# Second block's convolved q: transposes through PSUM replaced by a DRAM round trip into channel-major rows, with the counts and waits around it

A Trainium2 kernel in raw Bass, reviewed for correctness before it was run.

## The reference

~~~python
import numpy as np
import jax
import jax.numpy as jnp
def _softmax(x, axis=-1):
    return jax.nn.softmax(x, axis=axis)
def _gelu(x):
    return jax.nn.gelu(x, approximate=True)
def _silu(x):
    return jax.nn.silu(x)
def _sigmoid(x):
    return jax.nn.sigmoid(x)
def _layernorm(x, axis=-1, eps=1e-05):
    m = jnp.mean(x, axis=axis, keepdims=True)
    v = jnp.var(x, axis=axis, keepdims=True)
    return (x - m) / jnp.sqrt(v + eps)
def _scatter_add(tgt, idx, src, axis=0):
    return tgt.at[idx].add(src)
def _segment_sum(src, seg, n):
    return jax.ops.segment_sum(src, seg, n)
kernel_name = 'mk_conv_preact_d2_conv_nchw512_r4_0d3fc5'
def setup_inputs(seed: int=0):
    np.random.seed(seed)
    _w = jnp.asarray
    def _rec_inputs():
        import jax
        import jax.numpy as jnp
        _gk = jax.random.key(seed)
        x = -0.000125 + 0.9999 * jax.random.normal(jax.random.fold_in(_gk, 1), (16, 128, 16, 16), jnp.float32)
        return x
    x = _rec_inputs()
    def _L0_conv_setup():
        import jax, jax.numpy as jnp
        import numpy as np
        B, DIM, H, W = (16, 128, 16, 16)
        HEADS, DH = (8, 16)
        INNER = HEADS * DH
        EPS = 1e-05
        def chan_ln(x, g):
            mean = jnp.mean(x, axis=1, keepdims=True)
            var = jnp.var(x, axis=1, keepdims=True)
            return (x - mean) * jax.lax.rsqrt(var + EPS) * g[None, :, None, None]
        def depthwise3x3(x, w):
            return jax.lax.conv_general_dilated(x, w, window_strides=(1, 1), padding='SAME', feature_group_count=x.shape[1], dimension_numbers=('NCHW', 'OIHW', 'NCHW'))
        key = jax.random.key(seed)
        ks = jax.random.split(key, 8)
        def w(k, shape, scale=0.05):
            return jax.random.normal(k, shape, dtype=jnp.float32) * scale
        return {'fmap': jax.random.normal(ks[0], (B, DIM, H, W), dtype=jnp.float32), 'g_norm': jnp.ones((DIM,), jnp.float32), 'q_w1': w(ks[1], (INNER, DIM)), 'q_dw': w(ks[2], (INNER, 1, 3, 3)), 'k_w1': w(ks[3], (INNER, DIM)), 'k_dw': w(ks[4], (INNER, 1, 3, 3)), 'v_w1': w(ks[5], (INNER, DIM)), 'v_dw': w(ks[6], (INNER, 1, 3, 3)), 'out_w': w(ks[7], (DIM, INNER)), 'g_out': jnp.ones((DIM,), jnp.float32)}
    _L0_conv_all = _L0_conv_setup()
    _L0_conv_in = {k: v for k, v in _L0_conv_all.items() if k in ('g_norm', 'q_w1', 'q_dw', 'k_w1', 'k_dw', 'v_w1', 'v_dw', 'out_w', 'g_out')}
    del _L0_conv_all
    def _L1_conv_setup():
        import jax, jax.numpy as jnp
        from jax import lax
        import numpy as np
        DIM = 8
        BN_EPS = 1e-05
        ATT_EPS = 1e-15
        key = jax.random.key(seed)
        ks = jax.random.split(key, 6)
        B, C, H, W = (2, 128, 32, 32)
        total_dim = 128
        c3 = 3 * total_dim
        x = jax.random.normal(ks[0], (B, C, H, W), dtype=jnp.float32)
        w_qkv = jax.random.normal(ks[1], (c3, C), dtype=jnp.float32) * 0.02
        w_dw = jax.random.normal(ks[2], (c3, 1, 5, 5), dtype=jnp.float32) * 0.05
        w_pw = jax.random.normal(ks[3], (c3, 8, 1, 1), dtype=jnp.float32) * 0.1
        w_proj = jax.random.normal(ks[4], (128, 2 * total_dim), dtype=jnp.float32) * 0.02
        bn_gamma = jnp.ones((128,), jnp.float32)
        bn_beta = jnp.zeros((128,), jnp.float32)
        bn_mean = jnp.zeros((128,), jnp.float32)
        bn_var = jnp.ones((128,), jnp.float32)
        return {'x': x, 'w_qkv': w_qkv, 'w_dw': w_dw, 'w_pw': w_pw, 'w_proj': w_proj, 'bn_gamma': bn_gamma, 'bn_beta': bn_beta, 'bn_mean': bn_mean, 'bn_var': bn_var}
    _L1_conv_all = _L1_conv_setup()
    _L1_conv_in = {k: v for k, v in _L1_conv_all.items() if k in ('w_qkv', 'w_dw', 'w_pw', 'w_proj', 'bn_gamma', 'bn_beta', 'bn_mean', 'bn_var')}
    del _L1_conv_all
    return {'x': x, 'L0_conv_g_norm': _L0_conv_in['g_norm'], 'L0_conv_q_w1': _L0_conv_in['q_w1'], 'L0_conv_q_dw': _L0_conv_in['q_dw'], 'L0_conv_k_w1': _L0_conv_in['k_w1'], 'L0_conv_k_dw': _L0_conv_in['k_dw'], 'L0_conv_v_w1': _L0_conv_in['v_w1'], 'L0_conv_v_dw': _L0_conv_in['v_dw'], 'L0_conv_out_w': _L0_conv_in['out_w'], 'L0_conv_g_out': _L0_conv_in['g_out'], 'L1_conv_w_qkv': _L1_conv_in['w_qkv'], 'L1_conv_w_dw': _L1_conv_in['w_dw'], 'L1_conv_w_pw': _L1_conv_in['w_pw'], 'L1_conv_w_proj': _L1_conv_in['w_proj'], 'L1_conv_bn_gamma': _L1_conv_in['bn_gamma'], 'L1_conv_bn_beta': _L1_conv_in['bn_beta'], 'L1_conv_bn_mean': _L1_conv_in['bn_mean'], 'L1_conv_bn_var': _L1_conv_in['bn_var']}
def reference(x, L0_conv_g_norm, L0_conv_q_w1, L0_conv_q_dw, L0_conv_k_w1, L0_conv_k_dw, L0_conv_v_w1, L0_conv_v_dw, L0_conv_out_w, L0_conv_g_out, L1_conv_w_qkv, L1_conv_w_dw, L1_conv_w_pw, L1_conv_w_proj, L1_conv_bn_gamma, L1_conv_bn_beta, L1_conv_bn_mean, L1_conv_bn_var):
    import jax
    import jax.numpy as jnp
    def _L0_conv_ref(fmap, g_norm, q_w1, q_dw, k_w1, k_dw, v_w1, v_dw, out_w, g_out):
        import jax, jax.numpy as jnp
        import numpy as np
        B, DIM, H, W = (16, 128, 16, 16)
        HEADS, DH = (8, 16)
        INNER = HEADS * DH
        EPS = 1e-05
        def chan_ln(x, g):
            mean = jnp.mean(x, axis=1, keepdims=True)
            var = jnp.var(x, axis=1, keepdims=True)
            return (x - mean) * jax.lax.rsqrt(var + EPS) * g[None, :, None, None]
        def depthwise3x3(x, w):
            return jax.lax.conv_general_dilated(x, w, window_strides=(1, 1), padding='SAME', feature_group_count=x.shape[1], dimension_numbers=('NCHW', 'OIHW', 'NCHW'))
        scale = DH ** (-0.5)
        x = chan_ln(fmap, g_norm)
        def proj(w1, dw):
            t = jnp.einsum('bcxy,oc->boxy', x, w1)
            return depthwise3x3(t, dw)
        q, k, v = (proj(q_w1, q_dw), proj(k_w1, k_dw), proj(v_w1, v_dw))
        def split_heads(t):
            b = t.shape[0]
            t = t.reshape(b, HEADS, DH, H * W)
            return t.transpose(0, 1, 3, 2).reshape(b * HEADS, H * W, DH)
        q, k, v = map(split_heads, (q, k, v))
        q = jax.nn.softmax(q, axis=-1) * scale
        k = jax.nn.softmax(k, axis=-2)
        ctx = jnp.einsum('bnd,bne->bde', k, v)
        out = jnp.einsum('bnd,bde->bne', q, ctx)
        out = out.reshape(B, HEADS, H * W, DH).transpose(0, 1, 3, 2)
        out = out.reshape(B, INNER, H, W)
        out = jax.nn.silu(out)
        out = jnp.einsum('bcxy,oc->boxy', out, out_w)
        return chan_ln(out, g_out)
    def _L1_conv_ref(x, w_qkv, w_dw, w_pw, w_proj, bn_gamma, bn_beta, bn_mean, bn_var):
        import jax, jax.numpy as jnp
        from jax import lax
        import numpy as np
        DIM = 8
        BN_EPS = 1e-05
        ATT_EPS = 1e-15
        B, C, H, W = x.shape
        dn = ('NCHW', 'OIHW', 'NCHW')
        qkv = jnp.einsum('bchw,oc->bohw', x, w_qkv)
        y = lax.conv_general_dilated(qkv, w_dw, (1, 1), [(2, 2), (2, 2)], feature_group_count=w_dw.shape[0], dimension_numbers=dn)
        y = lax.conv_general_dilated(y, w_pw, (1, 1), [(0, 0), (0, 0)], feature_group_count=w_pw.shape[0] // w_pw.shape[1], dimension_numbers=dn)
        mqkv = jnp.concatenate([qkv, y], axis=1)
        N = H * W
        mqkv = mqkv.reshape(B, -1, 3 * DIM, N)
        q = jax.nn.relu(mqkv[:, :, :DIM])
        k = jax.nn.relu(mqkv[:, :, DIM:2 * DIM])
        v = mqkv[:, :, 2 * DIM:]
        v = jnp.pad(v, ((0, 0), (0, 0), (0, 1), (0, 0)), constant_values=1.0)
        vk = jnp.einsum('bhdn,bhen->bhde', v, k)
        out = jnp.einsum('bhde,bhen->bhdn', vk, q)
        out = out[:, :, :-1] / (out[:, :, -1:] + ATT_EPS)
        out = out.reshape(B, -1, H, W)
        out = jnp.einsum('bchw,oc->bohw', out, w_proj)
        inv = bn_gamma / jnp.sqrt(bn_var + BN_EPS)
        out = out * inv[None, :, None, None] + (bn_beta - bn_mean * inv)[None, :, None, None]
        return out
    def _gn(v, G=32, eps=1e-05):
        B_, C_, H_, W_ = v.shape
        g = v.reshape(B_, G, C_ // G, H_, W_)
        m = jnp.mean(g, axis=(2, 3, 4), keepdims=True)
        s = jnp.var(g, axis=(2, 3, 4), keepdims=True)
        return ((g - m) / jnp.sqrt(s + eps)).reshape(v.shape)
    def _ln_c(v, eps=1e-06):
        m = jnp.mean(v, axis=1, keepdims=True)
        s = jnp.var(v, axis=1, keepdims=True)
        return (v - m) / jnp.sqrt(s + eps)
    def _ln_t(v, eps=1e-05):
        m = jnp.mean(v, axis=-1, keepdims=True)
        s = jnp.var(v, axis=-1, keepdims=True)
        return (v - m) / jnp.sqrt(s + eps)
    def _to_tokens(v):
        B_, C_, H_, W_ = v.shape
        return v.reshape(B_, C_, H_ * W_).transpose(0, 2, 1)
    def _from_tokens(t, like):
        B_, C_, H_, W_ = like.shape
        return t.transpose(0, 2, 1).reshape(B_, C_, H_, W_)
    x = x + _L0_conv_ref(_gn(x), L0_conv_g_norm, L0_conv_q_w1, L0_conv_q_dw, L0_conv_k_w1, L0_conv_k_dw, L0_conv_v_w1, L0_conv_v_dw, L0_conv_out_w, L0_conv_g_out)
    x = x + _L1_conv_ref(_gn(x), L1_conv_w_qkv, L1_conv_w_dw, L1_conv_w_pw, L1_conv_w_proj, L1_conv_bn_gamma, L1_conv_bn_beta, L1_conv_bn_mean, L1_conv_bn_var)
    return x
_drawn_inputs = setup_inputs
def setup_inputs(seed=0):
    import zlib
    import numpy as np
    out = dict(_drawn_inputs(seed))
    spreads = {'L0_conv_g_norm': (1.0, 0.6),
     'L0_conv_g_out': (1.0, 0.6),
     'L1_conv_bn_gamma': (1.0, 0.6),
     'L1_conv_bn_beta': (0.0, 0.338),
     'L1_conv_bn_mean': (0.0, 0.1),
     'L1_conv_bn_var': (1.0, 0.6)}
    factors = {'L0_conv_q_w1': 8.0,
     'L0_conv_q_dw': 8.0,
     'L0_conv_k_w1': 8.0,
     'L0_conv_k_dw': 8.0,
     'L1_conv_w_qkv': 7.312,
     'L1_conv_w_dw': 8.0,
     'L1_conv_w_pw': 8.0,
     'L1_conv_w_proj': 7.686}
    for name, (base, spread) in spreads.items():
        noise = np.random.default_rng([zlib.crc32(name.encode()), seed]).standard_normal(out[name].shape)
        drawn = base * np.exp(spread * noise) if base else spread * noise
        out[name] = jnp.asarray(drawn.astype(out[name].dtype))
    for name, factor in factors.items():
        out[name] = (out[name] * factor).astype(out[name].dtype)
    return out
~~~

## The kernel before

This version passed the check below.

Parts that the change does not touch are left out, as marked.

~~~python
from contextlib import ExitStack
import concourse.bass as bass
from concourse import mybir
F32 = mybir.dt.float32
F32R = mybir.dt.float32r
I32 = mybir.dt.int32
ALU = mybir.AluOpType
ACT = mybir.ActivationFunctionType
AX = mybir.AxisListType
P = 128
C = 128
B, HH, WW = 16, 16, 16
NPOS = HH * WW
PAIRS = B // 2
PC = 2 * NPOS
XL, XH = 4, 4
CG = 8
NG = 3 * C // CG
GT = C // CG
NQ = 4
QC = C // NQ
NS = NG // 2
TS = GT // 2
HC = C // 2
UC = NS * CG
US = 256
CHUNK = 8
NC = NS // CHUNK
XQ = 4
QN = B * HH // XQ
GR = (0, 0), (0, 1), (1, 0), (1, 1)
VARIANT = 1, 0, 0, 2
HD0 = 16
HD1 = 8
NH1 = C // HD1
K0, K1 = 3, 5
PITCH = 8
PAD = 16
FRONT1 = 11
X_BANKS = 0, 1, 3
SETS_AHEAD = 2
SINGLE_SETS = 2
ROW_QUAD = 0, 1, 3, 2
GN1 = ((0, 2, 8), (2, 5, 10), (5, 8, 13))
KV_AT = 320
TSLOTS = 4
EPS = 1e-5
ATT_EPS = 1e-15
RSQRT_MAGIC = 1595932665.0
N0, N1 = -0.703952253, 0.703952253 * 2.38924456
H0, H1, H2 = 0.375, -1.25, 1.875
def conv_blocks_kernel(nc, x, g_norm, q_w1, q_dw, k_w1, k_dw, v_w1, v_dw, out_w, g_out,
                       w_qkv, w_dw, w_pw, w_proj, bn_gamma, bn_beta, bn_mean, bn_var, out):
    ctx = ExitStack()
    with ctx:
        def sb(name, shape, dt=F32):
            return ctx.enter_context(nc.sbuf_tensor(name, shape, dt))
        def sem(name):
            return ctx.enter_context(nc.semaphore(name))
        xin = sb("xin", [P, B * NPOS])
        half0 = xin[:, :].rearrange("p (i n) -> p i n", i=PAIRS)
        xres = sb("xres", [P, PAIRS, PC])
        cpos0 = sb("cpos0", [P, PAIRS * XL * C])
        tband = sb("tband", [P, TSLOTS, K1 * 3 * QC])
        taps = sb("taps", [P, NS * K1 * PITCH])
        ring_v = sb("ring_v", [P, 2, 2, XL * NQ, QC + 1])
        ctxm = sb("ctxm", [P, 2, 2, C + NH1])
        n0, n1 = (2 * PAD + NG * ks * PITCH for ks in (K0, K1))
        zrow0 = cpos0[0:CG, 0:n0]
        zrow1 = xres[0:CG].rearrange("p i n -> p (i n)")[:, 0:n1]
        dwst1 = cpos0[0:CG, n0:n0 + NG * K1 * K1]
        dwst0 = cpos0[0:CG, n0 + NG * K1 * K1:n0 + NG * (K1 * K1 + K0 * K0)]
        rows0 = nc.dram_tensor("tap_rows0", (CG, n0), F32).ap()
        rows1 = nc.dram_tensor("tap_rows1", (CG, n1), F32).ap()
        w0t = sb("w0t", [P, 3 * C])
        owt = sb("owt", [P, C])
        w1t = sb("w1t", [P, 3 * C])
        wpt = sb("wpt", [P, 2, C])
        w1q = sb("w1q", [P, C])
        pw = sb("pw", [P, NS, CG])
        ident = sb("ident", [P, P])
        mean4 = sb("mean4", [P, P])
        mask16 = sb("mask16", [P, P])
        mask8 = sb("mask8", [P, P])
        mask_c = sb("mask_c", [P, CG])
        row_edge = sb("row_edge", [P, 2])
        mask_b = sb("mask_b", [P, 2])
# ... lines 88 to 116 left out
        with nc.sbuf_tensor("cin", [P, NC, XH, XQ, CHUNK, QN], F32) as cin:
# ... lines 118 to 123 left out
        banks = ctx.enter_context(nc.psum_tensor("bank", [P, 8, 512], F32))
# ... lines 125 to 184 left out
        s_pr = sem("a_proj_done")
        s_zt = sem("a_z_transposed")
        s_x1 = sem("x1_ready")
        s_xg1 = sem("b_xg_ready")
        s_q1 = sem("b_q_ready")
        s_k1 = sem("b_k_ready")
        s_vr = sem("b_v_half_out_of_psum")
        s_qp = sem("b_q_product_done")
        s_v1 = sem("b_v_ready")
        s_vfirst = sem("b_v_of_second_halfs_first_pair_ready")
        s_kv = sem("b_kv_done")
        s_kvm = sem("b_kv_masked")
        s_qt1 = sem("b_q_transposed")
        s_qc1 = sem("b_q_channel_major")
        s_num = sem("b_attn_done")
        s_div = sem("b_attn_divided")
        s_ot = sem("b_attn_transposed")
        s_half = sem("b_attn_channel_major")
        s_xb = sem("c_residual_biased")
        s_fin = sem("b_proj_done")
        s_y = sem("y_natural")
        s_out = [sem(f"out_stored_{n}") for n in ("even", "odd")]
        block = ctx.enter_context(nc.Block())
        def tile(t, xl):
            return t[:, xl * P:(xl + 1) * P]
        def image(t, b):
            return t.rearrange("p (n y b) -> p n y b", b=2, y=HH)[:, :, :, b]
        def image3(t, b):
            return t.rearrange("p (l h y b) -> p l h y b", l=XL, h=XH, b=2)[:, :, :, :, b]
        def natural(t):
            return t.rearrange("p (y h l) -> p l h y", h=XH, l=XL)
        def over_quarters(t):
            return t.unsqueeze(1).broadcast_to([P, NQ, QC])
        def by_quarter(t):
            return t.rearrange("p (h e) -> p h e", h=NQ)
        def quad(n):
            return slice(QC * n, QC * (n + 1))
        def heads_q(n):
            return cpos[0][:, :, :, quad(n)].rearrange("p i x (h d) -> p (i x) h d", d=HD0)
        def over_heads(t, n):
            return t[:, n].unsqueeze(3).broadcast_to([P, PAIRS * XL, 2, HD0])
        def half(n):
            return slice(HC * n, HC * (n + 1))
        def kv_sums(n):
            t = bank[6][:, KV_AT:KV_AT + 2 * (QC + 1)] if n < PAIRS else bank[4][:, 0:2 * (QC + 1)]
            return t.rearrange("p (b c) -> p b c", b=2)
        def unit(n):
            return banks[:, 2 * n:2 * n + 2, :].rearrange("p b n -> p (b n)").rearrange("p (l z) -> p l z", l=XL)
        def set_banks(n):
            if n >= 2 * NS - SINGLE_SETS:
                return 2 * ((NS // 2 + n - (2 * NS - SINGLE_SETS) - SINGLE_SETS // 2) % 4)
# ... lines 236 to 238 left out
        def blocks(t):
            return t.rearrange("p (x c) -> p x c", c=QC)
        def odd_quads(queue, g, r, to, q, done):
            frm = to - 1 if r == 0 else (to + 1) % XH
            queue.dma_start(cin[quad(2 * g + r), :, to, q], cin[quad(2 * g + 1 - r), :, frm, q]).then_inc(done, 16)
        def both_odd_quads(queue, g, r, c):
            to, frm = (cin[quad(2 * g + n), c, :, XQ - 1] for n in (r, 1 - r))
            queue.dma_start(to[:, 1:4:2], frm[:, 2::-2] if r else frm[:, 0:3:2]).then_inc(s_db[c], 16)
        def copied_odd_quads(i, to, g, r):
            frm = to - 1 if r == 0 else (to + 1) % XH
            o = i % 2 * QN // 2
            return (cin[quad(2 * g + n), 0, t, XQ - 1, :, o:o + QN // 2] for n, t in ((r, to), (1 - r, frm)))
        @block.sync
        def _(sp):
# ... lines 253 to 255 left out
            sp.dma_start(staging[:, 4 * C:7 * C].rearrange("p (t c) -> p t c", t=3),
                          w_qkv.rearrange("(t p) c -> p t c", t=3)).then_inc(s_w, 16)
            sp.dma_start(wproj, w_proj).then_inc(s_w, 16)
            sp.dma_start(pwst, w_pw.rearrange("(t p) c h w -> p t (c h w)", t=3)).then_inc(s_w, 16)
            for n, vec in enumerate((g_out, bn_gamma, bn_beta, bn_mean, bn_var)):
                sp.dma_start(vecs[:, n + 1:n + 2], vec.rearrange("(c a) -> c a", a=1)).then_inc(s_w, 16)
            sp.wait_ge(s_z0, 1)
            sp.dma_start(rows0, zrow0).then_inc(s_r0, 16)
            sp.wait_ge(s_z1, 1)
            sp.dma_start(rows1, zrow1).then_inc(s_r1, 16)
            def spread(rows, ks, done):
                size = NS * ks * PITCH
                for g in range(2):
                    for r in range(2):
                        for l in range(XL):
                            o = PAD + g * size + ks // 2 - 2 - l + 4 * (1 - r)
                            at = QC * (2 * g + r) + CG * l
                            sp.dma_start(taps[at:at + CG, 0:size], rows[:, o:o + size]).then_inc(done, 16)
            def odd_quads_of_block(b):
                for q in range(XQ - 1):
                    sp.wait_ge(s_cin, 2 * PAIRS * b + 4 * (q + 1))
                    for to in (1, 3):
                        for g, r in GR:
                            odd_quads(sp, g, r, to, q, s_da)
                sp.wait_ge(s_cin, 2 * PAIRS * (b + 1))
                for r in range(2 * b):
                    both_odd_quads(sp, 0, r, 0)
                for c in range(1, NC):
                    for g, r in GR:
                        both_odd_quads(sp, g, r, c)
            sp.wait_ge(s_r0, 16)
            spread(rows0, K0, s_t0)
            odd_quads_of_block(0)
            sp.wait_ge(s_r1, 16)
            sp.wait_ge(s_tn, NS)
            spread(rows1, K1, s_t1)
            odd_quads_of_block(1)
            for i in range(PAIRS):
                for b in range(2):
                    sp.wait_ge(s_y, 2 * i + b + 1)
                    sp.dma_start(out[2 * i + b].rearrange("c h w -> c (h w)"),
                                 ring_b[:, i % 2, b * NPOS:(b + 1) * NPOS]).then_inc(s_out[i % 2], 16)
            for n in range(2):
                sp.wait_ge(s_out[n], 16 * PAIRS)
        @block.gpsimd
        def _(pool):
            g = nc.gpsimd
            links = [0]
            def link(ins):
                links[0] += 1
                ins.then_inc(s_pool, 1)
                pool.wait_ge(s_pool, links[0])
            g.memset(mean4[:, :], 1.0 / 4)
            link(g.memset(ident[:, :], 0.0))
# ... lines 310 to 324 left out
            def tap_rows():
                pool.wait_ge(s_dw, 16 * 4)
                rows = zrow0[:, PAD:PAD + NG * K0 * PITCH].rearrange("c (g s k n) -> c g s k n", g=2, s=NS, k=K0)
                src = dwst0.rearrange("c (s g k n) -> c g s k n", s=NS, g=2, k=K0)
# ... lines 329 to 353 left out
            def layernorm(n):
                scale, w, less = ln_s[:, n % 2, :], lnw[:, n % 2, 0, :], lnw[:, n % 2, 1, :]
                pool.wait_ge(s_lmv, n + 1)
                if n >= 1:
                    pool.wait_ge(s_ln, n)
                rsqrt(scale, w, lnt[:, 0, :], lnt[:, 1, :],
                      (lambda: pool.wait_ge(s_nrm, n - 1)) if n >= 2 else None)
                g.tensor_tensor(out=ln_b[:, n % 2, :], in0=less, in1=scale, op=ALU.mult).then_inc(s_ln, 1)
            def fold_batchnorm():
                w, y, t = (bn_tmp[:, n:n + 1] for n in range(3))
                pool.wait_ge(s_w, 16 * 8)
                link(g.tensor_scalar(w, vecs[:, 5:6], EPS, 1.0, ALU.add, ALU.mult))
                rsqrt(bn_inv[:, :], w, y, t)
# ... lines 367 to 374 left out
            def band(n, ks, weight):
                if n >= TSLOTS:
                    pool.wait_ge(s_grp, n - TSLOTS + 1)
                src = taps[:, 0:NS * ks * PITCH].rearrange("p (s k n) -> p s k n", s=NS, k=ks)[:, n % NS]
                dst = tband[:, n % TSLOTS, 0:ks * 3 * QC].rearrange("p (k v z) -> p k v z", k=ks, v=3)[:, :, 0]
# ... lines 380 to 387 left out
            def q_shift(n):
                pool.wait_ge(s_qm, n + 1)
                g.tensor_tensor(out=heads_q(n), in0=heads_q(n), in1=over_heads(qmax, n),
                                op=ALU.subtract).then_inc(s_qs, 1)
            def q_scale(n):
                pool.wait_ge(s_qr, n + 1)
                g.tensor_tensor(out=heads_q(n), in0=heads_q(n), in1=over_heads(qsum, n),
                                op=ALU.mult).then_inc(s_qn, 1)
            pool.wait_ge(s_t0, 16 * WW)
            pool.wait_ge(s_mask, 1)
            for n in range(NS):
                if n == TSLOTS:
# ... lines 400 to 407 left out
            def mask_v(i, ready, values=None):
# ... lines 409 to 412 left out
                last.then_inc(ready, 1)
            pool.wait_ge(s_ce, NS)
            for step in range(PAIRS + 4):
                if step < PAIRS:
                    if step >= 2:
                        pool.wait_ge(s_cx, step - 1)
                    mask_v(step, s_vm)
                if 0 <= step - 4 < PAIRS:
                    layernorm(PAIRS + step - 4)
            for i in range(PAIRS):
                pool.wait_ge(s_vr, 2 * (i + 1))
                pool.wait_ge(s_cx, PAIRS) if i < 2 else pool.wait_ge(s_kv, i - 1)
                mask_v(i, s_v1, ring_b[:, i % 2, :])
                if i == 2:
                    pool.wait_ge(s_t1, 16 * WW)
                    pool.wait_ge(s_wte, 2)
                if 0 <= i - 2 < TSLOTS:
                    band1(i - 2)
            for n in range(TSLOTS, NS):
                band1(n)
            pool.wait_ge(s_ce, 2 * NS)
            for i in range(1, PAIRS):
                pool.wait_ge(s_kv, PAIRS + i - 1)
                mask_v(i, s_v1)
        @block.scalar
        def _(act):
            a = nc.scalar
            for n, w in enumerate((q_w1, k_w1, v_w1, out_w)):
                act.dma_start(wst[n], w).then_inc(s_w0, 16)
            act.dma_start(vecs[:, 0:1], g_norm.rearrange("(c a) -> c a", a=1)).then_inc(s_w0, 16)
            for t, w in enumerate((q_dw, k_dw, v_dw)):
                n = GT * K0 * K0
                act.dma_start(dwst0[:, t * n:(t + 1) * n].rearrange("c (g k) -> c g k", g=GT),
                              w.rearrange("(g c) a h w -> c g (a h w)", c=CG)).then_inc(s_dw, 16)
            act.dma_start(dwst1.rearrange("c (g k) -> c g k", g=NG),
                          w_dw.rearrange("(g c) a h w -> c g (a h w)", c=CG)).then_inc(s_dw, 16)
            act.wait_ge(s_ident, 1)
            a.activation(kneg[:, 0:1], ident[:, 0:1], ACT.Exp)
# ... lines 451 to 472 left out
            def xn(i):
                act.wait_ge(s_nrm_t, i + 1)
                if i >= 2:
                    act.wait_ge(s_qkv, 2 * (i - 1))
                a.copy(ring_c[:, i % 2, :], bank[2][:, :]).then_inc(s_xn, 1)
            act.wait_ge(s_gn, 1)
            xg(0)
# ... lines 480 to 502 left out
            for to in (1, 3):
                for h, r in GR:
                    to_quad, from_quad = copied_odd_quads(PAIRS - 2, to, h, r)
                    a.copy(to_quad, from_quad).then_inc(s_odd, 1)
            act.wait_ge(s_cin, 2 * PAIRS)
            for r in range(2):
                to_quad, from_quad = copied_odd_quads(PAIRS - 1, 3, 1, r)
                a.copy(to_quad, from_quad).then_inc(s_odd, 1)
            act.wait_ge(s_wt, 2)
            a.copy(w1t[:, :].rearrange("p (t h e) -> p h t e", t=3, e=HD1),
# ... lines 513 to 543 left out
            def q_out(i):
                if i >= 2:
                    act.wait_ge(s_o, i - 1)
                a.copy(ring_b[:, i % 2, :], bank[1][:, :]).then_inc(s_qc, 1)
            def k_out(i):
                act.wait_ge(s_kt, i + 1)
                if i >= 2:
                    act.wait_ge(s_cx, i - 1)
                a.copy(ring_c[:, i % 2, :], bank[2][:, :]).then_inc(s_kp, 1)
            def tanh(i):
                act.wait_ge(s_o, i + 1)
                if i >= 2:
                    act.wait_ge(s_pr, i - 1)
                a.activation(ring_d[:, i % 2, :], bank[4][:, :], ACT.Tanh, scale=0.5).then_inc(s_th, 1)
            def z_normed(i):
                if i == 0:
# ... lines 560 to 573 left out
            def front1(i):
                act.wait_ge(s_cx, PAIRS) if i < 2 else act.wait_ge(s_kv, i - 1)
                act.wait_ge(s_o, PAIRS) if i < 2 else act.wait_ge(s_v1, i - 1)
                for n in range(2):
                    act.wait_ge(s_cin, 2 * (PAIRS + i) + n + 1)
                    at = slice(n * PC // 2, (n + 1) * PC // 2)
                    ps = unit(n)
                    a.activation(ring_c[:, i % 2, at].rearrange("p (l c) -> p l c", l=XL),
                                 ps[:, :, HC:2 * HC], ACT.Relu)
                    a.copy(ring_b[:, i % 2, at].rearrange("p (l c) -> p l c", l=XL),
                           ps[:, :, 2 * HC:3 * HC]).then_inc(s_vr, 1)
            def raw_q_out(i):
                act.wait_ge(s_qp, i + 1)
                act.wait_ge(s_pr, PAIRS) if i < 2 else act.wait_ge(s_num, i - 1)
                a.activation(ring_d[:, i % 2, :].rearrange("p (b n y) -> p b n y", b=2, y=HH),
                             bank[4][:, :].rearrange("p (n y b) -> p b n y", b=2, y=HH), ACT.Relu).then_inc(s_q1, 1)
            def q_out1(n):
                act.wait_ge(s_qt1, n + 1)
                act.wait_ge(s_num, PAIRS + n - 1)
                to = ring_d[:, n % 2, :].rearrange("p (b l h y) -> p b l h y", b=2, l=XL, h=XH)
                frm = bank[3][:, :].rearrange("p (l h y b) -> p b l h y", l=XL, h=XH, b=2)
                for b in range(2):
                    a.activation(to[:, b, :, 0:2], frm[:, b, :, 0:2], ACT.Relu)
                    last = a.activation(to[:, b, :, 2:4], frm[:, b, :, 3:1:-1], ACT.Relu)
                last.then_inc(s_qc1, 1)
            def half_out(i):
                act.wait_ge(s_ot, i + 1)
                a.copy(half0[:, i, :], bank[7][:, :]).then_inc(s_half, 1)
            for step in range(FRONT1 + PAIRS + 4):
                if 0 <= step - 3 < PAIRS:
                    tanh(step - 3)
                if 0 <= step - 1 < PAIRS:
                    q_out(step - 1)
                if 0 <= step - 5 < PAIRS:
                    z_normed(step - 5)
                if 0 <= step - 1 < PAIRS:
# ... lines 610 to 613 left out
                if 0 <= n + 1 < PAIRS:
                    xg1(n + 1)
                if 0 <= n - 4 < PAIRS:
                    half_out(n - 4)
                if 0 <= n < PAIRS:
                    front1(n)
                    raw_q_out(n)
                if n == PAIRS - 1:
                    last_odd_quads_of_block1()
                if 0 <= n - 4 < TSLOTS:
                    edges(NS + n - 4, K1)
                if n == PAIRS + 1:
                    for k in range(2):
                        edges(NS + TSLOTS + k, K1)
            def k_relu(i):
                if i == 0:
                    act.wait_ge(s_ce, NS + 2 * TS)
                k = cpos[1][:, i].rearrange("p x c -> p (x c)")
                a.activation(k, k, ACT.Relu).then_inc(s_k1, 1)
            for n in range(TSLOTS, NS):
                if n >= TSLOTS + 2:
                    edges(NS + n, K1)
                if n >= 2 * TS + TSLOTS:
                    k_relu(n - 2 * TS - TSLOTS)
            for i in range(PAIRS - TSLOTS, PAIRS):
                k_relu(i)
            act.wait_ge(s_fold, 2)
            for i in range(PAIRS):
                last = a.activation(xres[:, i, :], xres[:, i, :], ACT.Identity, bias=bn_bias[:, :])
            last.then_inc(s_xb, 1)
            def half1_out(i):
                act.wait_ge(s_ot, PAIRS + i + 1)
                if i >= 2:
                    act.wait_ge(s_fin, i - 1)
                a.copy(half1[:, i % 2, :], bank[7][:, :]).then_inc(s_half, 1)
            act.wait_ge(s_grp, 2 * NS)
            for step in range(PAIRS + 3):
                if 0 <= step - 2 < PAIRS:
# ... lines 652 to 655 left out
        def _(dve):
# ... lines 657 to 707 left out
            def gn_scale(c, b0, n, work=None):
                dve.wait_ge(s_gnr, c + 1)
                rsqrt(gn_s[:, b0:b0 + n], n, work)
                v.scalar_tensor_tensor(out=gn_b[:, b0:b0 + n], in0=gtmp[:, 0, 0:n], scalar=-1.0,
                                       in1=gn_s[:, b0:b0 + n], op0=ALU.mult, op1=ALU.mult).then_inc(s_gn, 1)
            def tile_stats(n, src, xl):
                if xl == 0:
                    if n >= 1:
# ... lines 716 to 729 left out
            def conv_in(n, i, ps):
                o = i % 2 * QN // 2
                v.transpose(cin[:, :, 2 * n, i // 2, :, o:o + QN // 2],
                            ps[:, :, 0:UC].rearrange("p l (s c) -> p s l c", c=CG)).then_inc(s_cin, 1)
            def x_stats(b0, b1):
                for b in range(b0, b1):
# ... lines 736 to 774 left out
            def conv_out(n):
                dve.wait_ge(s_grp, n + 1)
                for q in range(2):
                    g = 2 * (n % TS) + q
# ... lines 779 to 783 left out
                    else:
                        last = v.transpose(to[:, :, :, g * CG:(g + 1) * CG], frm[:, 0:B * HH])
                last.then_inc(s_ce, 1)
            def q_max(n):
                dve.wait_ge(s_ce, 2 * n + 2)
                v.tensor_reduce(qmax[:, n], heads_q(n), op=ALU.max, axis=AX.X).then_inc(s_qm, 1)
            def q_sum(n):
# ... lines 791 to 836 left out
            def kv_mask(n):
# ... lines 838 to 843 left out
                v.tensor_tensor(ctxm[:, n % 2, :, C:C + NH1],
                                mask8[:, :].rearrange("p (h d) -> p h d", d=HD1)[:, :, 0].unsqueeze(1).broadcast_to([P, 2, NH1]),
                                kv[:, :, QC:QC + 1].broadcast_to([P, 2, NH1]), ALU.mult).then_inc(s_kvm, 1)
            def attn_div(n):
                dve.wait_ge(s_num, n + 1)
# ... lines 849 to 899 left out
                        conv_in(p, n, unit(p))
                if 0 <= n - 1 < PAIRS:
                    kv_mask(n - 1)
                i0, i1, at = GN1[2]
                if step == at:
                    gn_variance(4, 2 * i0, 2 * (i1 - i0), gn_sums[2])
                if step == at + 1:
                    gn_read(4, 2 * (i1 - i0), gn_sums[2])
                if 0 <= n - 1 < PAIRS:
                    attn_div(n - 1)
                if step == at + 1:
                    gn_scale(4, 2 * i0, 2 * (i1 - i0))
            for n in range(NS, 2 * NS):
                conv_out(n)
            dve.wait_ge(s_ce, 2 * NS)
            dve.wait_ge(s_kv, PAIRS - 1)
            for b in range(2):
                last = v.tensor_scalar(ring_v[:, 0, b, :, 0:QC], blocks(cpos[2][:, 0].rearrange("p x c -> p (x c)")),
                                       mask_b[:, b:b + 1], None, ALU.mult)
            last.then_inc(s_vfirst, 1)
            def y(i):
                dve.wait_ge(s_fin, i + 1)
                if i >= 2:
                    dve.wait_ge(s_out[i % 2], 32 * (i // 2))
                for b in range(2):
                    v.tensor_tensor(natural(ring_b[:, i % 2, b * NPOS:(b + 1) * NPOS]),
                                    bank[2][:, b * NPOS:(b + 1) * NPOS].rearrange("p (l h y) -> p l h y", l=XL, h=XH),
                                    image3(xres[:, i, :], b), ALU.add).then_inc(s_y, 1)
            dve.wait_ge(s_xb, 1)
# ... lines 929 to 936 left out
        def _(pe):
# ... lines 938 to 944 left out
            def gn_mean(c, k, b0, n, ps):
# ... lines 946 to 949 left out
                else:
                    product(ps[:, B:B + n], mean4[:, :], gtmp[:, 1, 0:n], start=False).then_inc(s_gnp, 1)
            def units(n, rows, w, n0):
                for l in range(XL):
                    for g in range(2):
# ... lines 955 to 970 left out
            def back(i):
                pe.wait_ge(s_nrm, i + 1)
                if i >= 1:
                    pe.wait_ge(s_xn, i)
                transposes(bank[2], lambda xl: tile(ring_b[:, i % 2, :], xl)).then_inc(s_nrm_t, 1)
            def front_units(i):
                pe.wait_ge(s_xn, i + 1)
# ... lines 978 to 983 left out
            for step in range(PAIRS + 3):
                if step < PAIRS:
# ... lines 986 to 989 left out
                    if i >= 3:
                        pe.wait_ge(s_nrm, i - 2)
                    transposes(bank[X_BANKS[i % 3]], lambda xl: tile(ring_a[:, i % 2, :], xl)).then_inc(s_xgt, 1)
                if step - 3 in (0, PAIRS - 2):
                    front_units(step - 3)
# ... lines 995 to 1004 left out
            pe.wait_ge(s_w, 16 * 8)
            pe.wait_ge(s_cin, 2 * PAIRS)
            for n in range(3):
                t_.transpose(tile(bank[4], n), wst[4 + n], ident[:, :])
            for n in range(3):
                last = product(tile(bank[5], n), pwrep[:, n].rearrange("p x c -> p (x c)"), ident[:, :])
            last.then_inc(s_wt, 1)
            def conv(n, ks):
                s, band = n % NS, tband[:, n % TSLOTS, :]
                order = [ks // 2] + [k for k in range(ks) if k != ks // 2]
                pe.wait_ge(s_tb, n + 1)
                if n >= NS:
                    pe.wait_ge(s_ce, 2 * NS - 8 + 2 * (n - (2 * NS - SINGLE_SETS)))
                elif s >= 4:
                    pe.wait_ge(s_ce, n - 3)
                if n == 0:
                    pe.wait_ge(s_da, (XQ - 1) * 16 * 8)
                    pe.wait_ge(s_odd, 2 * 8)
                if n in (CHUNK, 2 * CHUNK):
                    pe.wait_ge(s_db[n // CHUNK], 16 * 4)
                for k in order:
                    dy = k - ks // 2
                    lo, hi = max(0, -dy), min(HH, HH - dy)
                    for j in (0, 2, 1, 3):
                        o = (3 * k + VARIANT[j]) * QC
                        for g in range(2):
                            at = quad(j if n < NS else ROW_QUAD[j])
                            dst = bank[set_banks(n) + g][at, 0:B * HH].rearrange("p (q i n) -> p q i n", q=XQ, i=2)
                            src = cin[half(g), s // CHUNK, j, :, s % CHUNK].rearrange("p q (i n) -> p q i n", i=2)
                            last = product(dst[:, :, :, 2 * lo:2 * hi], band[half(g), o:o + QC],
                                           src[:, :, :, 2 * (lo + dy):2 * (hi + dy)],
                                           start=k == order[0], stop=k == order[-1])
                last.then_inc(s_grp, 1)
            def conv_two_sets(m):
                order = [K1 // 2] + [k for k in range(K1) if k != K1 // 2]
                pe.wait_ge(s_tb, NS + 2 * m + 2)
                if m >= 4:
                    pe.wait_ge(s_ce, NS + 2 * (m - 3))
                if m == 0:
                    pe.wait_ge(s_da, 2 * (XQ - 1) * 16 * 8)
                c = 2 * m // CHUNK
                if 2 * m % CHUNK == 0:
                    pe.wait_ge(s_db[c], (2 if c else 1) * 16 * 4)
                for k in order:
                    dy = k - K1 // 2
                    lo, hi = max(0, -dy), min(HH, HH - dy)
                    for variant, x0, x1 in ((0, 1, 3), (1, 0, 1), (2, 3, 4)):
                        at = (3 * k + variant) * QC
                        for h in range(2):
                            s = 2 * m + h
                            for g in range(2):
                                o = B * HH * (variant == 2)
                                dst = bank[set_banks(NS + 2 * m) + g][quad(2 * h + (variant == 0)), o:o + (x1 - x0) * B * HH]
                                src = cin[half(g), c, x0:x1, :, s % CHUNK].rearrange("p x q (i n) -> p (x q) i n", i=2)
# ... lines 1059 to 1062 left out
                            if k == order[-1] and variant == 2:
                                last.then_inc(s_grp, 1)
            def kq_transpose(i):
                if i == 0:
                    pe.wait_ge(s_ce, NS - 3)
                    pe.wait_ge(s_qn, NQ)
                else:
                    pe.wait_ge(s_ke, i)
                    pe.wait_ge(s_qc, i)
                transposes(bank[0], lambda xl: cpos[1][:, i, xl])
                transposes(bank[1], lambda xl: cpos[0][:, i, xl]).then_inc(s_kq, 1)
            for n in range(NS):
                if n == 2:
# ... lines 1076 to 1078 left out
            def k_back(i):
                pe.wait_ge(s_ke, i + 1)
                if i == 0:
                    pe.wait_ge(s_ce, NS)
                if i >= 1:
                    pe.wait_ge(s_kp, i)
                transposes(bank[2], lambda xl: tile(ring_a[:, i % 2, :], xl)).then_inc(s_kt, 1)
            def context(i):
                pe.wait_ge(s_kp, i + 1)
# ... lines 1088 to 1112 left out
            def z_transpose(i):
                pe.wait_ge(s_nrm, PAIRS + i + 1)
                if i >= 1:
                    pe.wait_ge(s_x1, i)
                transposes(bank[7], lambda xl: tile(ring_e[:, i % 2, :], xl)).then_inc(s_zt, 1)
            def qkv1(i):
                pe.wait_ge(s_xg1, i + 1)
                if i == 0:
                    pe.wait_ge(s_ke, PAIRS)
                    pe.wait_ge(s_qc, PAIRS)
                    pe.wait_ge(s_kp, PAIRS)
                    pe.wait_ge(s_cm, PAIRS)
                for n in range(2):
                    if i >= 1:
                        pe.wait_ge(s_vr, 2 * i - 1 + n)
                    units(n, ring_a[:, i % 2, :], w1t, 0).then_inc(s_qkv, 1)
            def raw_q(i):
                pe.wait_ge(s_q1, i) if i else pe.wait_ge(s_gnr, 4)
                product(bank[4][:, :], w1q[:, :], ring_a[:, i % 2, :]).then_inc(s_qp, 1)
            def q_transpose1(i):
                if i == 0:
                    pe.wait_ge(s_ce, 2 * NS - 4)
                else:
                    pe.wait_ge(s_qc1, i)
                transposes(bank[3], lambda xl: cpos[0][:, i, xl]).then_inc(s_qt1, 1)
            def kv_product(n):
                if n < PAIRS:
                    pe.wait_ge(s_vr, 2 * (n + 1))
                else:
                    pe.wait_ge(s_k1, n - PAIRS + 1)
                if n == PAIRS:
                    pe.wait_ge(s_vfirst, 1)
                else:
                    pe.wait_ge(s_v1, n + 1 if n < PAIRS else n)
                if n == 0:
                    pe.wait_ge(s_nrm, 2 * PAIRS)
                else:
                    pe.wait_ge(s_kvm, n)
                if 1 <= n < PAIRS:
                    pe.wait_ge(s_div, n)
                if n == PAIRS:
                    pe.wait_ge(s_ce, 2 * NS)
                for x in range(2 * XL if n < PAIRS else XL):
                    for q in range(NQ):
                        if n < PAIRS:
                            rows, cols = half(q // 2), slice(x * HC + q % 2 * QC, x * HC + q % 2 * QC + QC)
                            k, values = ring_c[rows, n % 2, cols], ring_v[rows, n % 2, :, 2 * x + q % 2, :]
                        else:
                            k, values = cpos[1][:, n - PAIRS, x, quad(q)], ring_v[:, n % 2, :, x * NQ + q, :]
                        to = kv_sums(n).rearrange("p b c -> p (b c)")[quad(q)]
                        last = product(to, k, values, start=x == 0,
                                       stop=x == (2 * XL if n < PAIRS else XL) - 1)
                last.then_inc(s_kv, 1)
            def attend1(n):
                pe.wait_ge(s_kvm, n + 1)
                pe.wait_ge(s_q1, n + 1) if n < PAIRS else pe.wait_ge(s_qc1, n - PAIRS + 1)
                if n == 0:
                    pe.wait_ge(s_nrm, 2 * PAIRS)
# ... lines 1171 to 1177 left out
            def o_transpose(n):
# ... lines 1179 to 1181 left out
                else:
                    pe.wait_ge(s_half, n)
                transposes(bank[7], lambda xl: tile(ring_e[:, n % 2, :], xl)).then_inc(s_ot, 1)
            def gn_of_block1(c, k):
                i0, i1, _ = GN1[c]
# ... lines 1187 to 1243 left out
            for n in range(2 * NS - SINGLE_SETS, 2 * NS):
                conv(n, K1)
            def final(i, half):
                if half == 1:
                    pe.wait_ge(s_half, PAIRS + i + 1)
                elif i >= 1:
                    pe.wait_ge(s_y, 2 * i)
                last = product(bank[2][:, :], wpt[:, half, :], half1[:, i % 2, :] if half else half0[:, i, :],
                               start=half == 0, stop=half == 1)
                if half == 1:
                    last.then_inc(s_fin, 1)
            for step in range(PAIRS + 3):
                if 0 <= step - 3 < PAIRS:
                    if step > 3:
                        final(step - 3, 0)
                    final(step - 3, 1)
                if 0 <= step - 2 < PAIRS:
                    o_transpose(PAIRS + step - 2)
                if step < PAIRS:
                    q_transpose1(step)
                if step == 0:
                    final(0, 0)
                if 0 <= step - 1 < PAIRS:
                    attend1(PAIRS + step - 1)
                if step < PAIRS:
                    kv_product(PAIRS + step)
_INS = ["x", "L0_conv_g_norm", "L0_conv_q_w1", "L0_conv_q_dw", "L0_conv_k_w1", "L0_conv_k_dw", "L0_conv_v_w1",
        "L0_conv_v_dw", "L0_conv_out_w", "L0_conv_g_out", "L1_conv_w_qkv", "L1_conv_w_dw", "L1_conv_w_pw",
        "L1_conv_w_proj", "L1_conv_bn_gamma", "L1_conv_bn_beta", "L1_conv_bn_mean", "L1_conv_bn_var"]
def kernel(**inputs):
    import numpy as _np
    import concourse.bacc as _bacc
# ... lines 1276 to 1279 left out
    for name in _INS:
        a = _np.ascontiguousarray(inputs[name])
        arrays[f"in_{name}_dram"] = a
        args.append(nc.dram_tensor(f"in_{name}_dram", a.shape, _mybir.dt.from_np(a.dtype), kind="ExternalInput").ap())
    shape = inputs["x"].shape
    args.append(nc.dram_tensor("out_dram", shape, _mybir.dt.float32, kind="ExternalOutput").ap())
# ... lines 1286 to 1289 left out
~~~

## The change

The convolved q of the second block no longer goes through VectorE `conv_out` and TensorE transposes. ScalarE copies each q set pair out of PSUM into a free ring. SyncE stores it to `q_rows` in DRAM and reads it back channel-major into `cpos0`, and `q_out1` applies the ReLU from there. This takes eight `conv_out` calls off VectorE and eight transpose groups off TensorE, and the `s_ce` thresholds drop by `TS` to match.

~~~diff
--- before.py
+++ after.py
@@ -38,8 +38,9 @@
 PAD = 16
 FRONT1 = 11
 X_BANKS = 0, 1, 3
 SETS_AHEAD = 2
+QPAIRS = TS // 2
 SINGLE_SETS = 2
 ROW_QUAD = 0, 1, 3, 2
 GN1 = ((0, 2, 8), (2, 5, 10), (5, 8, 13))
 KV_AT = 320
@@ -71,8 +72,9 @@
         dwst1 = cpos0[0:CG, n0:n0 + NG * K1 * K1]
         dwst0 = cpos0[0:CG, n0 + NG * K1 * K1:n0 + NG * (K1 * K1 + K0 * K0)]
         rows0 = nc.dram_tensor("tap_rows0", (CG, n0), F32).ap()
         rows1 = nc.dram_tensor("tap_rows1", (CG, n1), F32).ap()
+        q_rows = nc.dram_tensor("q_rows", (QPAIRS, 2 * P, 2 * B * HH), F32).ap()
         w0t = sb("w0t", [P, 3 * C])
         owt = sb("owt", [P, C])
         w1t = sb("w1t", [P, 3 * C])
         wpt = sb("wpt", [P, 2, C])
@@ -193,9 +195,11 @@
         s_v1 = sem("b_v_ready")
         s_vfirst = sem("b_v_of_second_halfs_first_pair_ready")
         s_kv = sem("b_kv_done")
         s_kvm = sem("b_kv_masked")
-        s_qt1 = sem("b_q_transposed")
+        s_qev = sem("b_second_q_out_of_psum")
+        s_qrow = sem("b_second_q_in_dram")
+        s_qch = sem("b_second_q_rows_back")
         s_qc1 = sem("b_q_channel_major")
         s_num = sem("b_attn_done")
         s_div = sem("b_attn_divided")
         s_ot = sem("b_attn_transposed")
@@ -204,8 +208,11 @@
         s_fin = sem("b_proj_done")
         s_y = sem("y_natural")
         s_out = [sem(f"out_stored_{n}") for n in ("even", "odd")]
         block = ctx.enter_context(nc.Block())
+        q_channels = cpos0[:, :].rearrange("p (l h n) -> p l h n", l=XL, h=XH)
+        def q_staging(m):
+            return rings[:, 2 * (m % 2)].rearrange("p s (f n) -> p s (f n)", f=2)
         def tile(t, xl):
             return t[:, xl * P:(xl + 1) * P]
         def image(t, b):
             return t.rearrange("p (n y b) -> p n y b", b=2, y=HH)[:, :, :, b]
@@ -289,8 +296,20 @@
             sp.wait_ge(s_r1, 16)
             sp.wait_ge(s_tn, NS)
             spread(rows1, K1, s_t1)
             odd_quads_of_block(1)
+            for m in range(QPAIRS):
+                sp.wait_ge(s_qev, m + 1)
+                rows = q_rows[m].rearrange("(z h g o) n -> h g z o n", h=2, g=2, o=CG)
+                for h in range(2):
+                    for g in range(2):
+                        sp.dma_start(rows[h, g], q_staging(m)[half(h), g]).then_inc(s_qrow, 16)
+                sp.wait_ge(s_qrow, 16 * 4 * (m + 1))
+                to = q_channels[quad(m)].rearrange("p l h n -> p l (h n)")
+                for r, h0, h1 in ((1, 1, 3), (0, 0, 1), (0, 3, 4)):
+                    f = B * HH * (h0 == 3)
+                    frm = q_rows[m, P * r:P * (r + 1)].rearrange("(l c) n -> c l n", c=QC)[:, :, f:f + (h1 - h0) * B * HH]
+                    sp.dma_start(to[:, :, h0 * B * HH:h1 * B * HH], frm).then_inc(s_qch, 16)
             for i in range(PAIRS):
                 for b in range(2):
                     sp.wait_ge(s_y, 2 * i + b + 1)
                     sp.dma_start(out[2 * i + b].rearrange("c h w -> c (h w)"),
@@ -429,9 +448,9 @@
                 if 0 <= i - 2 < TSLOTS:
                     band1(i - 2)
             for n in range(TSLOTS, NS):
                 band1(n)
-            pool.wait_ge(s_ce, 2 * NS)
+            pool.wait_ge(s_ce, 2 * NS - TS)
             for i in range(1, PAIRS):
                 pool.wait_ge(s_kv, PAIRS + i - 1)
                 mask_v(i, s_v1)
         @block.scalar
@@ -586,16 +605,22 @@
                 act.wait_ge(s_qp, i + 1)
                 act.wait_ge(s_pr, PAIRS) if i < 2 else act.wait_ge(s_num, i - 1)
                 a.activation(ring_d[:, i % 2, :].rearrange("p (b n y) -> p b n y", b=2, y=HH),
                              bank[4][:, :].rearrange("p (n y b) -> p b n y", b=2, y=HH), ACT.Relu).then_inc(s_q1, 1)
+            def second_q_out(m):
+                act.wait_ge(s_grp, NS + 2 * m + 2)
+                if m >= 2:
+                    act.wait_ge(s_qrow, 16 * 4 * (m - 1))
+                n = set_banks(NS + 2 * m)
+                a.copy(q_staging(m), banks[:, n:n + 2, :]).then_inc(s_qev, 1)
             def q_out1(n):
-                act.wait_ge(s_qt1, n + 1)
+                if n == 0:
+                    act.wait_ge(s_qch, 16 * 3 * QPAIRS)
                 act.wait_ge(s_num, PAIRS + n - 1)
-                to = ring_d[:, n % 2, :].rearrange("p (b l h y) -> p b l h y", b=2, l=XL, h=XH)
-                frm = bank[3][:, :].rearrange("p (l h y b) -> p b l h y", l=XL, h=XH, b=2)
+                frm = q_channels[:, :, :, n * 2 * HH:(n + 1) * 2 * HH].rearrange("p l h (y b) -> p b (l h) y", b=2)
                 for b in range(2):
-                    a.activation(to[:, b, :, 0:2], frm[:, b, :, 0:2], ACT.Relu)
-                    last = a.activation(to[:, b, :, 2:4], frm[:, b, :, 3:1:-1], ACT.Relu)
+                    last = a.activation(ring_d[:, n % 2, b * NPOS:(b + 1) * NPOS].rearrange("p (x y) -> p x y", y=HH),
+                                        frm[:, b], ACT.Relu)
                 last.then_inc(s_qc1, 1)
             def half_out(i):
                 act.wait_ge(s_ot, i + 1)
                 a.copy(half0[:, i, :], bank[7][:, :]).then_inc(s_half, 1)
@@ -622,18 +647,21 @@
                     last_odd_quads_of_block1()
                 if 0 <= n - 4 < TSLOTS:
                     edges(NS + n - 4, K1)
                 if n == PAIRS + 1:
+                    second_q_out(0)
                     for k in range(2):
                         edges(NS + TSLOTS + k, K1)
             def k_relu(i):
                 if i == 0:
-                    act.wait_ge(s_ce, NS + 2 * TS)
+                    act.wait_ge(s_ce, NS + TS)
                 k = cpos[1][:, i].rearrange("p x c -> p (x c)")
                 a.activation(k, k, ACT.Relu).then_inc(s_k1, 1)
             for n in range(TSLOTS, NS):
                 if n >= TSLOTS + 2:
                     edges(NS + n, K1)
+                if n in (TSLOTS + 1, TSLOTS + 3, TSLOTS + 5):
+                    second_q_out((n - TSLOTS + 1) // 2)
                 if n >= 2 * TS + TSLOTS:
                     k_relu(n - 2 * TS - TSLOTS)
             for i in range(PAIRS - TSLOTS, PAIRS):
                 k_relu(i)
@@ -908,11 +936,11 @@
                 if 0 <= n - 1 < PAIRS:
                     attn_div(n - 1)
                 if step == at + 1:
                     gn_scale(4, 2 * i0, 2 * (i1 - i0))
-            for n in range(NS, 2 * NS):
+            for n in range(NS + TS, 2 * NS):
                 conv_out(n)
-            dve.wait_ge(s_ce, 2 * NS)
+            dve.wait_ge(s_ce, 2 * NS - TS)
             dve.wait_ge(s_kv, PAIRS - 1)
             for b in range(2):
                 last = v.tensor_scalar(ring_v[:, 0, b, :, 0:QC], blocks(cpos[2][:, 0].rearrange("p x c -> p (x c)")),
                                        mask_b[:, b:b + 1], None, ALU.mult)
@@ -1013,9 +1041,9 @@
                 s, band = n % NS, tband[:, n % TSLOTS, :]
                 order = [ks // 2] + [k for k in range(ks) if k != ks // 2]
                 pe.wait_ge(s_tb, n + 1)
                 if n >= NS:
-                    pe.wait_ge(s_ce, 2 * NS - 8 + 2 * (n - (2 * NS - SINGLE_SETS)))
+                    pe.wait_ge(s_ce, 2 * NS - TS - 8 + 2 * (n - (2 * NS - SINGLE_SETS)))
                 elif s >= 4:
                     pe.wait_ge(s_ce, n - 3)
                 if n == 0:
                     pe.wait_ge(s_da, (XQ - 1) * 16 * 8)
@@ -1037,10 +1065,12 @@
                 last.then_inc(s_grp, 1)
             def conv_two_sets(m):
                 order = [K1 // 2] + [k for k in range(K1) if k != K1 // 2]
                 pe.wait_ge(s_tb, NS + 2 * m + 2)
-                if m >= 4:
-                    pe.wait_ge(s_ce, NS + 2 * (m - 3))
+                if 4 <= m < 4 + QPAIRS:
+                    pe.wait_ge(s_qev, m - 3)
+                elif m >= 4:
+                    pe.wait_ge(s_ce, NS + 2 * (m - 3) - TS)
                 if m == 0:
                     pe.wait_ge(s_da, 2 * (XQ - 1) * 16 * 8)
                 c = 2 * m // CHUNK
                 if 2 * m % CHUNK == 0:
@@ -1128,14 +1158,8 @@
                     units(n, ring_a[:, i % 2, :], w1t, 0).then_inc(s_qkv, 1)
             def raw_q(i):
                 pe.wait_ge(s_q1, i) if i else pe.wait_ge(s_gnr, 4)
                 product(bank[4][:, :], w1q[:, :], ring_a[:, i % 2, :]).then_inc(s_qp, 1)
-            def q_transpose1(i):
-                if i == 0:
-                    pe.wait_ge(s_ce, 2 * NS - 4)
-                else:
-                    pe.wait_ge(s_qc1, i)
-                transposes(bank[3], lambda xl: cpos[0][:, i, xl]).then_inc(s_qt1, 1)
             def kv_product(n):
                 if n < PAIRS:
                     pe.wait_ge(s_vr, 2 * (n + 1))
                 else:
@@ -1150,9 +1174,9 @@
                     pe.wait_ge(s_kvm, n)
                 if 1 <= n < PAIRS:
                     pe.wait_ge(s_div, n)
                 if n == PAIRS:
-                    pe.wait_ge(s_ce, 2 * NS)
+                    pe.wait_ge(s_ce, 2 * NS - TS)
                 for x in range(2 * XL if n < PAIRS else XL):
                     for q in range(NQ):
                         if n < PAIRS:
                             rows, cols = half(q // 2), slice(x * HC + q % 2 * QC, x * HC + q % 2 * QC + QC)
@@ -1258,10 +1282,8 @@
                         final(step - 3, 0)
                     final(step - 3, 1)
                 if 0 <= step - 2 < PAIRS:
                     o_transpose(PAIRS + step - 2)
-                if step < PAIRS:
-                    q_transpose1(step)
                 if step == 0:
                     final(0, 0)
                 if 0 <= step - 1 < PAIRS:
                     attend1(PAIRS + step - 1)
~~~

## The check

The check is the build for the chip, then a run in the instruction-level simulator with its race detector on. The run must end, and the outputs must be finite and agree with the reference within bounds. The ways it can end:

A. it passes
B. a data race: two accesses to the same memory (SBUF, PSUM or DRAM) that nothing orders, a PSUM bank conflict among them
C. a semaphore race: a wait that different increments can meet, or an increment or clear that is not ordered with a wait and can change what the wait sees
D. deadlock or hang: instructions wait on each other for ever, whether the build finds the cycle, the simulator stops, or the run times out
E. NaN or inf turns up in an output or on the way
F. wrong values: finite, but they differ from the reference by more than the check allows
G. a read of memory that was never written or still holds another tile's data, or an access out of bounds
H. the build refuses the kernel: no space, an operand or instruction that the hardware rules do not allow, or a check of the builder such as low-precision accumulation
I. the chip stops the program with an error

## The review, before the run

**Layout.** `conv_two_sets` puts set h in quadrants 2h (x=0 in columns 0:256, x=3 in 256:512) and 2h+1 (x=1, 2). Inside a quadrant the partition is l*8+o.
- The store view `"(z h g o) n -> h g z o n"` gives row (4r+l)*32 + 16h + 8g + o.
- The read-back takes rows 128r + 32l + c and places r=1 at h=1..2 and r=0 at h=0 and h=3. Channel 32m+c lands on partition 32m+c. Correct.
- In `q_out1`, `(l h)` merges (strides 1024 and 256), and each pair owns 32 columns in `(y b)` order. Correct.
- The store pairs `[8, 8, 512]` in DRAM with `[64, 512]` in SBUF. Element order agrees, but a builder that demands equal shapes would refuse it. This is a small risk.

**New semaphores.**
- `s_qrow` rises 64 per m. SyncE waits for the full 64(m+1) before going on, so ScalarE's wait for 64(m-1) can only mean that pair m-2 has landed.
- `s_qch` totals 3·16·4 = 192, and the wait is for exactly 192.
- `s_qev` rises once per m. TensorE waits for m-3 when m is 4..7, which is the previous owner of the same bank pair.

**Staging.** `rings[:, 0]` and `rings[:, 2]` appear to be `ring_a` and `ring_c`.
- `ring_a`'s last readers, `units` and `raw_q(7)`, are seen by ScalarE through `raw_q_out(7)`.
- `ring_c`'s last reader, `kv_product(7)`, is seen through `half_out(7)` (`s_ot`, back through `s_kvm` and `s_kv`).
- The DMA writes into `cpos0` follow block 0's `kq_transpose` in TensorE order, through `s_grp` and `s_qev`.

**Progress.** `second_q_out(0)` needs `s_grp` NS+2, which `edges(NS+5)` beside it already needed. Pairs 1 to 3 need bands whose edges are already issued. `k_relu(0)` now needs 32, reached by m=7. No cycle was found.

**`s_ce` counts.** The new final value is 24+16 = 40 = 2·NS-TS.
- `conv_two_sets(8)` waits for 26, which is m=4 drained.
- `conv(46)` waits for 32 (m=7) and `conv(47)` for 34 (m=8).
- The Pool, VectorE and `kv_product(PAIRS)` waits for 40 are right.

**The deleted `q_transpose1`.** Its first call carried `pe.wait_ge(s_ce, 2 * NS - 4)`. In the old count, 44 = NS+20 means that m=0..9 had been drained.

The single-set formula and the waits fix a rotation of four bank pairs. n=46 takes banks 6,7 after m=7, and n=47 takes banks 0,1 after m=8. So m=9 sits in banks 2,3. The old wait therefore covered bank 3 for the transpose and also bank 2 for the next TensorE work, `if step == 0: final(0, 0)`, which writes `bank[2][:, :]`.

`final(0, 0)` has no wait of its own: the `half == 1` branch is not taken, and `elif i >= 1` is false. After the change, TensorE reaches it straight from `conv(47)` having seen only `s_ce` ≥ 34. Draining m=9 is `conv_out(NS+18)` and `conv_out(NS+19)`, which needs 36 in the new count. `kv_product(PAIRS)`, with its wait for 40, comes after `final(0, 0)` in the same step.

Other routes to an ordering were looked for.
- `s_tb` ≥ 48 comes through the band and edges of set 2·NS-1. The band waits for `s_grp` 44, which is TensorE's own production of m=9 and not VectorE's read of it.
- ScalarE's `k_relu` waits only for 32.
- `s_half` and `s_div` belong to the first half.

None of these orders VectorE's transposes out of bank 2 before the matmul with `start=half == 0`. The values may well survive, since `conv(47)` gives VectorE some time. The accesses are still unordered, on the same bank and the same quadrants. The Trainium skill's PSUM page says TensorE writes and VectorE reads there must be kept apart by a semaphore.

**Least trust:** `final(0, 0)` on bank 2 against VectorE's drain of m=9.

Chances: A 7%, B 80%, C 2%, D 2%, E 0.5%, F 2%, G 0.5%, H 5%, I 1%.

Forecast: B

## The result

The version failed with a data race.

~~~text
PsumBankConflict: PSUM bank conflict (core 0): PE WRITE(bank) and the earlier DVE READ(bank) both use PSUM bank 2, partitions 0-31, and nothing orders them: the earlier instruction is DVE instruction #542 and engine PE is only synchronized with DVE instructions through #540. Two engines may not access one 2048-byte PSUM bank within the same 32-partition quadrant at the same time, reads included and whether or not their bytes overlap (here partitions 0-63 on DVE and 0-127 on PE): the bank is one single-ported RAM per partition and the hardware does not arbitrate. On trn2 the NEFF runs to completion and NRT reports TRAINIUM_NC_ERROR_TYPE_PSUM_COLLISION (NRT_EXEC_COMPLETED_WITH_ERR, code 1004), a colliding read can return corrupted data and a colliding Activation or DVE write is mostly dropped; measured for every pairing of a PE write, an Activation read or write and a DVE read or write in one block, clean across quadrants and across banks. Order the two with a semaphore wait, or put them on different banks. (neuron-cc's scheduler fences such pairs, in a pass concourse does not run; Tile serializes the accesses to each PSUM bank.)
Prior Instruction I-2470 : DVE StreamTranspose out=[dt.float32@cpos2_set+262176:[[4096, 64], [128, 32], [1, 8]]] in=[dt.float32@bank_set+1280:[[4096, 64], [1, 256]]] 
Current Instruction I-5544 :  PE Matmult out=[dt.float32@bank_set+1024:[[4096, 128], [1, 512]]] in=[dt.float32@xin_set:[[4096, 128], [1, 512]], dt.float32@wpt_set:[[256, 128], [1, 128]]] start_tensor_calc=True stop_tensor_calc=False tile_size=(128, 128) tile_position=(0, 0) 
~~~

## The repair

A later version passed the same check. Against the failing version:

~~~diff
--- before.py
+++ after.py
@@ -1264,19 +1264,21 @@
             for m in range(SETS_AHEAD, (NS - SINGLE_SETS) // 2):
                 if m == 3:
                     pe.wait_ge(s_half, PAIRS)
                 conv_two_sets(m)
             for n in range(2 * NS - SINGLE_SETS, 2 * NS):
                 conv(n, K1)
             def final(i, half):
                 if half == 1:
                     pe.wait_ge(s_half, PAIRS + i + 1)
-                elif i >= 1:
+                elif i == 0:
+                    pe.wait_ge(s_ce, 2 * NS - TS - 4)
+                else:
                     pe.wait_ge(s_y, 2 * i)
                 last = product(bank[2][:, :], wpt[:, half, :], half1[:, i % 2, :] if half else half0[:, i, :],
                                start=half == 0, stop=half == 1)
                 if half == 1:
                     last.then_inc(s_fin, 1)
             for step in range(PAIRS + 3):
                 if 0 <= step - 3 < PAIRS:
                     if step > 3:
                         final(step - 3, 0)
~~~

## Why

**The fault.** The change deletes `q_transpose1` and its call in the last TensorE loop, which was the first TensorE work of step 0 there. Its first call held `pe.wait_ge(s_ce, 2 * NS - 4)`. That wait guarded the transpose into `bank[3]`. It was also the only thing that ordered the next TensorE work in that step, `if step == 0: final(0, 0)`, after VectorE's drain of the same bank pair. `final(0, 0)` writes `bank[2][:, :]`. It had no wait of its own, because `half == 1` is false and `elif i >= 1` is false.

**The banks.** With NS = 24 and SINGLE_SETS = 2, the single-set formula in `set_banks` gives `2 * (11 % 4)` = 6 for n = 46 and `2 * (12 % 4)` = 0 for n = 47. Set pair m = 9 of `conv_two_sets`, which is sets NS+18 and NS+19, sits in banks 2 and 3.

The tool's addresses agree.
- The read starts at `bank_set+1280` = 2·512 + 256, which is bank 2 from column 256 on.
- Its output starts at `cpos2_set+262176` = 64·4096 + 32, which is column 32 of `cpos[2]`. Column 32 is `g * CG` with g = 4, and `g = 2 * (n % TS) + q` then gives n % TS = 2 with q = 0. Taking `cpos[2]` as the third run of TS sets, this is `conv_out(NS + 18)`.

The writing matmul covers `bank_set+1024`, 512 columns and 128 partitions. It has start set and stop clear, with `xin` and `wpt` as operands. That is `final(0, 0)`.

**The counts.** In the failing version `conv_out` runs for n from NS+TS, so `s_ce` counts 24 + (sets drained since NS+8).
- TensorE's last `s_ce` wait before `final(0, 0)` is in `conv(47)`: 2·24 − 8 − 8 + 2 = 34. That covers NS+8 to NS+17.
- NS+18 and NS+19 need 36.
- The next wait, for 40 in `kv_product(PAIRS)`, comes after `final(0, 0)` in the same step.

So TensorE has no knowledge of the first transposes of NS+18. This fits "only synchronized with DVE instructions through #540" with the conflicting read at #542. The transposes that make up `conv_out` are partly among the lines left out, so which instruction is #541 is not counted out here.

Before the change the wait for 44 meant 24 + 20, which drained NS to NS+19. It held back `final(0, 0)` as well.

**The repair.** It gives `final` a branch `elif i == 0:` with `pe.wait_ge(s_ce, 2 * NS - TS - 4)`, which is 36. Both sets of m = 9 are then drained before bank 2 is written. This is the deleted wait in the new count.

The `else:` keeps `pe.wait_ge(s_y, 2 * i)` for i of 1 and more, exactly as before, so that line has nothing to do with the cure.

It is a real ordering and not a way round the detector. VectorE's increment follows its last transpose of the set, and the wait shown in `conv_out(NS + 19)` is on `s_grp` increments that TensorE issues earlier in its own order. No cycle is added, and the repaired version passed. The DRAM round trip, the staging buffers and the other lowered thresholds are unchanged in it, so they were not the cause.

**Not settled.** The runs do not show whether the two accesses would have met in time, or what values the failing version would have produced.

## On a chip

Yes, if the two accesses meet in time: the Trainium skill's PSUM page says that a TensorE write and a VectorE read on one bank and quadrant raise `PSUM_COLLISION`, can return wrong data to the reader and end with status 1004, and the tool message says the same. If the matmul ran wholly first, the code shows that VectorE would transpose a projection product into `cpos[2]` in place of the convolved v that bank 2 held. How the timing falls on a chip is not shown.

## The review in hindsight

The forecast and the place were right. The deciding step was to ask what else the deleted `pe.wait_ge(s_ce, 2 * NS - 4)` had been ordering, beyond the transpose that it stood in front of. The review turned 44 into "m=0..9 drained", placed m=9 in banks 2 and 3 from the single-set formula in `set_banks` and the waits, and saw that the next TensorE statement, `final(0, 0)`, writes bank 2 with no wait.

It then compared the remaining 34 with the 36 needed and looked for another route through `s_tb`, `s_half`, `s_div` and `s_grp` before settling. The tool named the same bank, engines and kind of access. The review's remark that the values "may well survive" is a guess that no run tests. The small chance given to a refused store shape did not come about, since the repaired version keeps that store and passed.

## What to carry to other kernels

When a change deletes a helper that contains a wait, list every later instruction on that engine that relied on the wait, up to the next wait on the same semaphore that covers at least as much, and any work on other engines that this engine's increments release, and not only the work the helper did. Translate the threshold into the sets or trips it covered, find the banks they occupy, and check who reads or writes those banks next. When a counter's total is lowered, restate each deleted threshold in the new count as well as the edited ones, and check whether anything still needs it. Accesses of two engines to one PSUM bank and quadrant must be ordered, for example by a semaphore wait, even where the writer seems to arrive late.
